# A change to a kernel

A Trainium2 kernel in Tile. Each change is traced through the code before it is run; then its result is given, and at the end why.

## The inputs

From the reference program:

~~~python
kernel_name = 'mk_decoder_preln_d1_seqx_r4_2af991'
~~~

The reference program's inputs, by name, type and shape:

~~~text
x: float32 [4, 512, 512]
ctx_2048: float32 [4, 64, 512]
L0_attn_Wq: float32 [2048, 512]
L0_attn_Wk: float32 [2048, 512]
L0_attn_Wv: float32 [2048, 512]
L0_attn_Wa: float32 [16, 512]
L0_attn_Wb: float32 [16, 512]
L0_attn_Wg: float32 [2048, 512]
L0_attn_Wo: float32 [512, 2048]
L0_attn_cw_q: float32 [2048, 4]
L0_attn_cb_q: float32 [2048]
L0_attn_cw_k: float32 [2048, 4]
L0_attn_cb_k: float32 [2048]
L0_attn_cw_v: float32 [2048, 4]
L0_attn_cb_v: float32 [2048]
L0_attn_A_log: float32 [16]
L0_attn_dt_bias: float32 [16]
L0_attn_norm_w: float32 [2048]
L0_xattn_Wq: float32 [512, 512]
L0_xattn_bq: float32 [512]
L0_xattn_Wkv: float32 [512, 1024]
L0_xattn_bkv: float32 [1024]
L0_xattn_Wp: float32 [512, 512]
L0_xattn_bp: float32 [512]
L0_ffn_ln1_w: float32 [512]
L0_ffn_ln2_w: float32 [512]
L0_ffn_wq: float32 [512, 2048]
L0_ffn_wk: float32 [512, 512]
L0_ffn_wv: float32 [512, 512]
L0_ffn_wo: float32 [2048, 512]
L0_ffn_qnorm_w: float32 [2048]
L0_ffn_knorm_w: float32 [512]
L0_ffn_router_w: float32 [512, 8]
L0_ffn_router_bias: float32 [8]
L0_ffn_wg: float32 [8, 512, 256]
L0_ffn_wu: float32 [8, 512, 256]
L0_ffn_wd: float32 [8, 256, 512]
~~~

## The kernel

This version passes the check below. Parts that the changes do not touch are left out, as marked.

~~~python
from contextlib import ExitStack
import numpy as np
import concourse.bass as bass
import concourse.tile as tile
from concourse import mybir
from concourse._compat import with_exitstack
F32 = mybir.dt.float32
AF = mybir.ActivationFunctionType
ALU = mybir.AluOpType
AX = mybir.AxisListType
PSUM = bass.MemoryType.PSUM
DRAM = bass.MemoryType.DRAM
P = 128
B, S, D = 4, 512, 512
NT = B * S // P
TB = S // P
KD = D // P
H1 = 16
HG = 2
NHG = H1 // HG
VD = H1 * P
M = 256
H2, HD2 = 16, 32
MAGIC = 1.5 * 2.0**23
H3, KV3, RD = 16, 4, 64
NE, NI = 8, 256
MASKED = -3.0e38
C_UP, C_LO, C_ONE, C_ID4, C_INV, N_TAB_A = 0, 1, 2, 3, 7, 15
C_ID, C_CAUSAL, C_ROPE, C_RANK, C_BEFORE, C_ONES, C_LIST, N_TAB = 0, 1, 2, 6, 7, 8, 9, 12
def _tables():
# ... lines 31 to 45 left out
    t[:, C_RANK, NE : 2 * NE] = np.arange(NE) * B * S
    t[:, C_RANK, 16 : 16 + NT] = c[:, :NT] * P + r
    t[:, C_RANK, 32:96] = np.arange(64)
    t[:, C_BEFORE] = r < c
# ... lines 50 to 55 left out
def row(ap, shape):
    return ap.partition_broadcast(shape[0])
@with_exitstack
def decoder(ctx: ExitStack, tc: tile.TileContext, a: dict, out: bass.AP):
# ... lines 60 to 62 left out
    const = ctx.enter_context(tc.tile_pool(name="const", bufs=1))
    tab = const.tile([P, C_LIST, P], F32, name="tab")
    nc.sync.dma_start(tab, a["tables"][:, 0:C_LIST, :])
    ident = tab[:, C_ID, :]
    mhalf = const.tile([P, 64], F32, name="mhalf")
    nc.vector.memset(mhalf, -0.5)
    def over(ap, n):
        return ap.unsqueeze(1).to_broadcast([P, n, ap.shape[1]])
    def along(ap, n):
        return ap.unsqueeze(2).to_broadcast([P, ap.shape[1], n])
    def rsqrt(dst, src, pool, add=0.0, mul=1.0):
        n = src.shape[1]
        t = pool.tile([P, 64], F32, name="rsq")
        nc.vector.tensor_scalar(t[:, :n], src, mul, add, ALU.mult, ALU.add)
        nc.gpsimd.tensor_tensor(dst, t[:, :n], mhalf[:, :n], ALU.pow)
    def layernorm(dst, src, pool):
        n = src.shape[1]
        mv = pool.tile([P, 4, 2], F32, name="ln_mv")
        for i in range(n):
            st = pool.tile([P, 6], F32, name="ln_st")
            nc.vector.bn_stats(st, src[:, i, :])
            nc.vector.bn_aggr(mv[:, i, :], st)
        rs = pool.tile([P, 4], F32, name="ln_rs")
        rsqrt(rs[:, :n], mv[:, :n, 1], pool, add=1e-5)
        for i in range(n):
            nc.vector.tensor_scalar(dst[:, i, :], src[:, i, :], mv[:, i, 0:1], rs[:, i : i + 1], ALU.subtract, ALU.mult)
    def chain(*gs):
        for g in gs:
            yield from g
    def run(*gs):
        for g in gs:
            for _ in g:
                pass
    def turns(*gs):
        gs = [(g, n) for g, n in gs if g is not None]
        while gs:
            left = []
            for g, n in gs:
                if all(next(g, gs) is not gs for _ in range(n)):
                    left.append((g, n))
            gs = left
            yield
    dram = ctx.enter_context(tc.tile_pool(name="dram", bufs=1, space=DRAM))
    x1d = dram.tile([NT, P, D], F32, name="x1d")
    with ExitStack() as st:
        keep = st.enter_context(tc.tile_pool(name="a_keep", bufs=1))
        wp = st.enter_context(tc.tile_pool(name="a_w", bufs=1))
        seq = st.enter_context(tc.tile_pool(name="a_seq", bufs=2))
        live = st.enter_context(tc.tile_pool(name="a_live", bufs=6))
        w2 = st.enter_context(tc.tile_pool(name="a_2", bufs=2))
        small = st.enter_context(tc.tile_pool(name="a_small", bufs=4))
        p_b = st.enter_context(tc.tile_pool(name="a_pb", bufs=4, space=PSUM))
        p_s = st.enter_context(tc.tile_pool(name="a_ps", bufs=2, space=PSUM))
        p_o = st.enter_context(tc.tile_pool(name="a_po", bufs=1, space=PSUM))
        tab_a = keep.tile([P, C_INV, P], F32, name="tab_a")
# ... lines 118 to 120 left out
        pp = keep.tile([P, 256], F32, name="pp")
# ... lines 122 to 125 left out
        wab = keep.tile([P, KD, 32], F32, name="wab")
        nc.sync.dma_start(wab, a["a_wab"])
        dtb = keep.tile([P, H1], F32, name="dtb")
        nc.sync.dma_start(dtb, row(a["a_dt"], [P, H1]))
        alog = keep.tile([P, H1], F32, name="alog")
        nc.sync.dma_start(alog, row(a["a_alog"], [P, H1]))
        nc.scalar.activation(alog, alog, AF.Exp)
        CH = 129 * P
        BLK = 32 * P + 32
        SLOTS = 3
        at_d = [dram.tile([HG * TB, CH], F32, name=f"at_d{n}") for n in range(SLOTS)]
        inv_d = [[dram.tile([HG * TB, CH], F32, name=f"{k}_d{n}") for k in "tx"] for n in range(2)]
        g_d = dram.tile([B, 2, H1 * TB, P], F32, name="g_d")
        r_d = [dram.tile([HG * TB, P], F32, name=f"r_d{n}") for n in range(SLOTS)]
        with tc.tile_pool(name="a_zero", bufs=1) as zp:
            zero = zp.tile([P, CH // P], F32, name="zero")
# ... lines 142 to 145 left out
        elim = [keep.tile([2 * HG * TB * 4] + s, F32, name=n) for n, s in (("iA", [32, 32]), ("iT", [32, 32]), ("iW", [256]))]
        Yd = [keep.tile([P, TB, 64], F32, name=f"Y{n}") for n in range(2)]
        for y in Yd:
            nc.gpsimd.memset(y, 0.0)
        def squares(d):
            return d[:, : P * P].rearrange("c (r t) -> r c t", r=P)
        def blocks(d):
            f = d.rearrange("c x -> (c x)").rearrange("(n x) -> n x", x=BLK)
            return f[:, : 32 * P].rearrange("n (r t) -> n r t", r=32)[:, :, 0:32]
        def chunks(t):
            return t.rearrange("p c j -> p (c j)")
        def scale(dst, src, by, p):
            for c in range(TB):
                nc.scalar.activation(dst[:, c, :], src[:, c, :], AF.Identity, scale=by[:, p * TB + c : p * TB + c + 1])
        seqs = {}
        def prologue(b):
            x = []
            for c in range(TB):
                t = w2.tile([P, D], F32, name="x_in")
# ... lines 165 to 169 left out
                if c == 0:
                    xnT = seq.tile([P, KD, S], F32, name="xnT")
                tp = p_b.tile([P, KD, P], F32, name="pb")
# ... lines 173 to 176 left out
            pab = p_b.tile([P, TB, 32], F32, name="pb")
# ... lines 178 to 180 left out
            g_a, lg, beta, gam, ngam, gend, gall = (seq.tile([P, H1, TB], F32, name=n) for n in ("g_a", "lg", "beta", "gam", "ngam", "gend", "gall"))
            nc.scalar.activation(beta, pab[:, :, 16:32].rearrange("p i h -> p h i"), AF.Sigmoid)
            nc.vector.tensor_tensor(g_a, pab[:, :, 0:16].rearrange("p i h -> p h i"), along(dtb, TB), ALU.add)
            y, z, w = (small.tile([P, H1, TB], F32, name=n, bufs=1) for n in ("sp_y", "sp_z", "sp_w"))
            nc.vector.scalar_tensor_tensor(y, g_a, -1.0, g_a, ALU.mult, ALU.min)
            nc.scalar.activation(y, y, AF.Exp)
            yield
# ... lines 188 to 197 left out
            nc.vector.tensor_scalar(y, y, 2.0, None, ALU.mult)
            nc.vector.scalar_tensor_tensor(y, g_a, 0.0, y, ALU.max, ALU.add)
            nc.vector.scalar_tensor_tensor(y, y, -1.0, along(alog, TB), ALU.mult, ALU.mult)
            nc.vector.tensor_scalar(lg, y, -200.0, None, ALU.max)
            yield
            lgf = lg.rearrange("p h i -> p (h i)")
            pg = p_b.tile([P, 3, H1 * TB], F32, name="pb")
            for n, m in enumerate((C_UP, C_LO, C_ONE)):
                nc.tensor.matmul(pg[:, n, :], tab_a[:, m, :], lgf, start=True, stop=True)
            for n, dst in enumerate((gam, gend, gall)):
                nc.scalar.activation(dst.rearrange("p h i -> p (h i)"), pg[:, n, :], AF.Exp)
            nc.vector.tensor_scalar(ngam, gam, -1.0, None, ALU.mult)
# ... lines 210 to 219 left out
            n2 = small.tile([P, H1, TB], mybir.dt.int32, name="n2", bufs=1)
# ... lines 221 to 224 left out
            tp = p_b.tile([H1 * TB, 2, P], F32, name="pb")
            nc.tensor.transpose(tp[:, 0, :], w.rearrange("p h i -> p (h i)"), ident)
            nc.tensor.transpose(tp[:, 1, :], gam.rearrange("p h i -> p (h i)"), ident)
            gr = small.tile([H1 * TB, 2, P], F32, name="gr", bufs=1)
# ... lines 229 to 236 left out
        def load_weights(m, *what):
            for n in what:
                if m < B * NHG:
                    t = wp.tile([P, KD, HG * P], F32, name=f"w{n}")
                    nc.sync.dma_start(t, a["a_w"][m % NHG][:, n])
                    weights[m, n] = t
        def conv(b, hg, p, m, wt, dst):
            h = hg * HG + p
            xnT = seqs[b][0]
            pj = p_b.tile([P, S], F32, name="pb")
# ... lines 247 to 254 left out
            ac = w2.tile([P, S], F32, name="cv", bufs=5)
# ... lines 256 to 264 left out
        def stage1(m):
# ... lines 266 to 269 left out
            def rows(n):
                ts = []
                for p in range(HG):
                    t = w2.tile([P, S], F32, name=f"row{n}")
                    nc.sync.dma_start(t, g_d[b, n, (hg * HG + p) * TB : (hg * HG + p + 1) * TB].rearrange("c t -> (c t)").partition_broadcast(P))
                    ts.append(t)
                return ts
            gb = rows(0)
            kT, kt = [], []
            ss = small.tile([P, HG * TB], F32, name="ss", bufs=2)
            for p in range(HG):
                t = live.tile([P, S], F32, name="kT")
# ... lines 282 to 285 left out
            for p in range(HG):
                tp = p_b.tile([P, TB, P], F32, name="pb")
                for c in range(TB):
                    nc.tensor.transpose(tp[:, c, :], kT[p][:, c * P : (c + 1) * P], ident)
                t = w2.tile([P, TB, P], F32, name="ktok")
                nc.scalar.copy(t, tp)
                kt.append(t)
                for c in range(TB):
                    junk = small.tile([P, P], F32, name="junk", bufs=2)
                    nc.scalar.activation(junk, tp[:, c, :], AF.Square, accum_out=ss[:, p * TB + c : p * TB + c + 1])
                yield
            rk, ee, ke = (small.tile([P, HG * TB], F32, name=n, bufs=2) for n in ("rk", "ee", "ke"))
            nr = small.tile([P, HG * TB], F32, name="nr", bufs=4)
# ... lines 299 to 306 left out
            for p in range(HG):
                e = w2.tile([P, TB, P], F32, name="em")
# ... lines 309 to 311 left out
            for p in range(HG):
                scale(em[p], em[p], ee, p)
                pk = p_b.tile([P, TB, P], F32, name="pb")
# ... lines 315 to 317 left out
                at = w2.tile([P, TB, P], F32, name="at")
# ... lines 319 to 324 left out
            for p in range(HG):
                q = w2.tile([P, S], F32, name="qh", bufs=2)
                yield from conv(b, hg, p, 0, wq, q)
                g = live.tile([P, S], F32, name="qg", bufs=4)
                nc.gpsimd.tensor_tensor(g, q, mb[p], ALU.mult)
                qg.append(g)
                t = w2.tile([P, S], F32, name="cv", bufs=5)
# ... lines 332 to 334 left out
                pq = p_b.tile([P, TB, P], F32, name="pb")
# ... lines 336 to 338 left out
                t = live.tile([P, TB, P], F32, name="pt", bufs=4)
# ... lines 340 to 343 left out
            pss = p_b.tile([P, HG * TB], F32, name="pb")
# ... lines 345 to 347 left out
            rq = small.tile([P, HG * TB], F32, name="rq", bufs=3)
# ... lines 349 to 352 left out
            for p in range(HG):
                t = live.tile([P, TB, P], F32, name="kdec", bufs=4)
# ... lines 355 to 360 left out
        def load_blocks(m):
            nb = HG * TB * 4
            A, T, W = (t[m % 2 * nb : (m % 2 + 1) * nb] for t in elim)
            nc.sync.dma_start(A, blocks(at_d[m % SLOTS]))
            inverses[m] = (A, T, W)
        def stage2_inverse(m):
            nb = HG * TB * 4
            A, T, W = inverses.pop(m)
            eng = nc.vector if m % 2 == 0 else nc.gpsimd
            ats = []
            for p in range(HG):
                cs = slice(p * TB, (p + 1) * TB)
                ao = w2.tile([P, TB, 2, 32], F32, name="ao", bufs=2)
                ah = w2.tile([P, TB, 64], F32, name="ah", bufs=2)
# ... lines 375 to 391 left out
            for p in range(HG):
                cs = slice(p * TB, (p + 1) * TB)
                t = w2.tile([P, TB, P], F32, name="T", bufs=2)
                x = w2.tile([P, TB, P], F32, name="X", bufs=4)
# ... lines 396 to 401 left out
        def stage2_values(m):
# ... lines 403 to 405 left out
            tp = p_b.tile([HG * TB, P], F32, name="pb")
            nc.tensor.transpose(tp, rq, ident)
            rr = small.tile([HG * TB, P], F32, name="rr", bufs=2)
# ... lines 409 to 411 left out
            for p in range(HG):
                t = yield from conv(b, hg, p, 2, wv, None)
                yield
                tp = p_b.tile([P, TB, P], F32, name="pb")
                for c in range(TB):
                    nc.tensor.transpose(tp[:, c, :], t[:, c * P : (c + 1) * P], ident)
                v = w2.tile([P, TB, P], F32, name="vn", bufs=4)
# ... lines 419 to 422 left out
            for p in range(HG):
                g = w2.tile([P, S], F32, name="gs", bufs=3)
# ... lines 425 to 428 left out
        def odd(t):
            return t.rearrange("p (b o j) -> p b o j", o=2, j=32)[:, :, 1, :]
        def even(t):
            return t.rearrange("p (b o j) -> p b o j", o=2, j=32)[:, :, 0, :]
        outs = {}
        def stage3(m):
# ... lines 435 to 439 left out
            for p in range(HG):
                py = p_b.tile([P, TB, 64], F32, name="pb")
# ... lines 442 to 446 left out
            for p in range(HG):
                pt_ = p_b.tile([P, TB, 32], F32, name="pb")
                for c in range(TB):
                    nc.tensor.matmul(pt_[0:32, c, :], Xs[p][:, c, 32:64], Yd[p][:, c, 0:32], start=True, stop=True)
                px = p_b.tile([P, TB, 64], F32, name="pb")
# ... lines 452 to 458 left out
            for p in range(HG):
                py = p_b.tile([P, TB, 64], F32, name="pb")
                for c in range(TB):
                    nc.tensor.matmul(py[64:128, c, :], ats[p][1][0:64, c, :], Ts[p][0:64, c, 0:64], start=True, stop=True)
                y = w2.tile([P, TB, 64], F32, name="Y6")
# ... lines 464 to 466 left out
            for p in range(HG):
                px = p_b.tile([P, TB, 64], F32, name="pb")
# ... lines 469 to 473 left out
            for p in range(HG):
                t = w2.tile([P, S], F32, name="rrow", bufs=2)
# ... lines 476 to 479 left out
            po = [p_o.tile([P, TB, P], F32, name=f"po{p}") for p in range(HG)]
            for c in range(TB):
                cs = slice(c * P, (c + 1) * P)
                rs = []
                for p in range(HG):
# ... lines 485 to 488 left out
                    pk = p_s.tile([P, P], F32, name="ps")
                    nc.tensor.matmul(pk, kT[p][:, cs], st_[p], start=True, stop=True)
                    r = small.tile([P, P], F32, name="r", bufs=3)
# ... lines 492 to 496 left out
                for p in range(HG):
                    pu = p_s.tile([P, P], F32, name="ps")
                    nc.tensor.matmul(pu, Xs[p][:, c, :], rs[p], start=True, stop=True)
                    u = small.tile([P, P], F32, name="u", bufs=4)
# ... lines 501 to 504 left out
                for p in range(HG):
                    h = hg * HG + p
                    if c < TB - 1:
                        pn = p_s.tile([P, P], F32, name="ps")
                        nc.tensor.matmul(pn, kd_[p][:, c, :], us[p], start=True, stop=True)
                        s_ = small.tile([P, P], F32, name="state", bufs=4)
# ... lines 511 to 522 left out
            if hg == 0:
                acc[b] = w2.tile([P, S], F32, name="acc", bufs=1)
            for p in range(HG):
                o_ = w2.tile([P, S], F32, name="og", bufs=2)
                nc.vector.scalar_tensor_tensor(o_, chunks(po[p]), nw[:, hg * HG + p : hg * HG + p + 1], gs[p], ALU.mult, ALU.mult)
                og.append(o_)
            for p in range(HG):
                sq = w2.tile([P, S], F32, name="cv", bufs=5)
# ... lines 531 to 538 left out
        def output(m):
            b, hg = divmod(m, NHG)
            og = outs.pop(m)
            wot = wp.tile([P, HG, D], F32, name="wot", bufs=2)
            nc.sync.dma_start(wot, a["a_wo"][hg])
            for c in range(TB):
                pw = p_b.tile([P, D], F32, name="pb")
                for p in range(HG):
                    nc.tensor.matmul(pw, og[p][:, c * P : (c + 1) * P], wot[:, p, :], start=p == 0, stop=p == HG - 1)
                if hg == 0:
                    xa[c] = w2.tile([P, D], F32, name="xa", bufs=4)
# ... lines 550 to 553 left out
            if hg == NHG - 1:
                pq = p_b.tile([P, TB], F32, name="pb")
                for c in range(TB):
                    nc.tensor.matmul(pq[:, c : c + 1], acc[b][:, c * P : (c + 1) * P], ones1, start=True, stop=True)
                rs = small.tile([P, TB], F32, name="a_rs")
                rsqrt(rs, pq, small, add=1e-6, mul=1.0 / VD)
                yield
                for c in range(TB):
                    xr = w2.tile([P, D], F32, name="x_in")
# ... lines 563 to 566 left out
        NP = B * NHG
# ... lines 568 to 570 left out
        for m in range(NP):
# ... lines 572 to 586 left out
            run(rest)
        run(output(NP - 1))
    x2d = dram.tile([NT, P, D], F32, name="x2d")
    x3d = dram.tile([NT, P, D], F32, name="x3d")
    CAP = B * S
    LISTS = NE * CAP + NE * P
    lists = dram.tile([LISTS, 2], F32, name="lists")
    nc.sync.dma_start(lists.rearrange("(p n) c -> p (n c)", p=P), a["tables"][:, C_LIST:N_TAB, :].rearrange("p a b -> p (a b)")[:, 0 : LISTS // P * 2])
    hd = dram.tile([CAP + P, D], F32, name="hd")
    acc = dram.tile([CAP + P, D], F32, name="acc")
    with ExitStack() as st:
        keep = st.enter_context(tc.tile_pool(name="b_keep", bufs=1))
        small = st.enter_context(tc.tile_pool(name="b_small", bufs=4))
        p_b = st.enter_context(tc.tile_pool(name="b_pb", bufs=3, space=PSUM))
        p_s = st.enter_context(tc.tile_pool(name="b_ps", bufs=2, space=PSUM))
        p_1 = st.enter_context(tc.tile_pool(name="b_p1", bufs=1, space=PSUM))
        wa = st.enter_context(tc.tile_pool(name="b_a", bufs=2))
        mid = st.enter_context(ExitStack())
        wq_ = mid.enter_context(tc.tile_pool(name="b_q", bufs=2))
        top = mid.enter_context(ExitStack())
        zero = wa.tile([P, 4, P], F32, name="eT", bufs=3).rearrange("p a b -> p (a b)")
# ... lines 608 to 610 left out
        x_keep = top.enter_context(tc.tile_pool(name="x_keep", bufs=1))
        wq = x_keep.tile([P, KD, D], F32, name="wq")
        nc.sync.dma_start(wq, a["b_wq"].rearrange("(k p) c -> p k c", p=P))
        wpj = x_keep.tile([P, KD, D], F32, name="wpj")
        nc.sync.dma_start(wpj, a["b_wp"].rearrange("(k p) c -> p k c", p=P))
        def rows(pool, n, src, w):
            t = pool.tile([P, w], F32, name=n)
            nc.sync.dma_start(t, row(a[src], [P, w]))
            return t
# ... lines 620 to 622 left out
        rw = keep.tile([P, KD, NE], F32, name="rw")
        nc.sync.dma_start(rw, a["d_rw"].rearrange("(k p) e -> p k e", p=P))
        prep = ExitStack()
        w1 = prep.enter_context(tc.tile_pool(name="b_1", bufs=1))
        w2 = prep.enter_context(tc.tile_pool(name="b_prep", bufs=1))
        wkv = w1.tile([P, KD, 2 * D], F32, name="wkv")
        nc.sync.dma_start(wkv, a["b_wkv"].rearrange("(k p) c -> p k c", p=P))
        bk = w1.tile([P, D], F32, name="bk")
        nc.sync.dma_start(bk, row(a["b_bk"], [P, D]))
        bv = w1.tile([P, KD], F32, name="bv")
        nc.sync.dma_start(bv, a["b_bv"])
        def transposed(src, pool, name, bufs=2):
            tp = p_b.tile([P, KD, P], F32, name="pb")
            for kd in range(KD):
                nc.tensor.transpose(tp[:, kd, :], src[:, kd * P : (kd + 1) * P], ident)
            t = pool.tile([P, KD, P], F32, name=name, bufs=bufs)
            nc.scalar.copy(t, tp)
            return t
        def quantised(dst, src, n, width):
            s = small.tile([P, H2], F32, name="fq_s")
            r = small.tile([P, H2], F32, name="fq_r")
            v = src.rearrange("p (n w) -> p n w", n=n)
            o = dst.rearrange("p (n w) -> p n w", n=n)
            nc.vector.tensor_reduce(s[:, :n], v, AX.X, ALU.max, apply_absolute_value=True)
            nc.vector.tensor_scalar(s[:, :n], s[:, :n], 1.0 / 127.0, 1e-8, ALU.mult, ALU.max)
            nc.vector.reciprocal(r[:, :n], s[:, :n])
            nc.vector.tensor_tensor(o, v, along(r[:, :n], width), ALU.mult)
            nc.vector.tensor_scalar(dst, dst, MAGIC, MAGIC, ALU.add, ALU.subtract)
            nc.vector.tensor_scalar(dst, dst, 127.0, -127.0, ALU.min, ALU.max)
            nc.gpsimd.tensor_tensor(o, o, along(s[:, :n], width), ALU.mult)
        ctxT = w1.tile([P, KD, M], F32, name="ctxT")
        for kt in range(2):
            c = w2.tile([P, D], F32, name="xn")
# ... lines 656 to 658 left out
        x_kT = x_keep.tile([P, KD, M], F32, name="x_kT")
        x_val = x_keep.tile([P, 2, D], F32, name="x_val")
        for kt in range(2):
            pk = p_b.tile([P, D], F32, name="pb")
            for kd in range(KD):
                nc.tensor.matmul(pk, ctxT[:, kd, kt * P : (kt + 1) * P], wkv[:, kd, 0:D], start=kd == 0, stop=kd == KD - 1)
            k = w2.tile([P, D], F32, name="xn")
            nc.vector.tensor_tensor(k, pk, bk, ALU.add)
            kq = w2.tile([P, D], F32, name="qq")
            quantised(kq, k, H2, HD2)
            t = transposed(kq, w2, "xT", bufs=1)
            nc.vector.tensor_copy(x_kT[:, :, kt * P : (kt + 1) * P], t)
        for c in range(KD):
            pv = p_b.tile([P, D], F32, name="pb")
            for kd in range(KD):
                nc.tensor.matmul(pv[:, :M], wkv[:, kd, D + c * P : D + (c + 1) * P], ctxT[:, kd, :], start=kd == 0, stop=kd == KD - 1)
            v = w2.tile([P, D], F32, name="xn")
            nc.vector.tensor_scalar(v[:, :M], pv[:, :M], bv[:, c : c + 1], None, ALU.add)
            vq = w2.tile([P, D], F32, name="qq")
            quantised(vq[:, :M], v[:, :M], 1, M)
            tp = p_b.tile([P, KD, P], F32, name="pb")
            for kt in range(2):
# ... lines 681 to 683 left out
        w2 = top.enter_context(tc.tile_pool(name="b_x", bufs=2))
        SC2 = 1.0 / P
        def rms(src, n, w2):
            ss = small.tile([P, 1], F32, name="rms_s")
            junk = w2.tile([P, D], F32, name="junk", bufs=1)
            nc.scalar.activation(junk, src, AF.Square, accum_out=ss)
            r = small.tile([P, 1], F32, name="rms_r")
            rsqrt(r, ss, small, add=1e-6, mul=1.0 / n)
            return r
        def rope(t, n, c):
            u = t.rearrange("p (h d) -> p h d", h=n)
            ang = tab[:, C_ROPE + c, :]
            t1 = wq_.tile([P, 4, RD], F32, name="rope_c")
            t2 = wq_.tile([P, 4, RD], F32, name="rope_s")
            hd = RD // 2
            nc.gpsimd.tensor_tensor(t2[:, :n, 0:hd], u[:, :, hd:RD], over(ang[:, RD : RD + hd], n), ALU.mult)
            nc.gpsimd.tensor_tensor(t2[:, :n, hd:RD], u[:, :, 0:hd], over(ang[:, RD + hd : 2 * RD], n), ALU.mult)
            nc.vector.tensor_tensor(t1[:, :n, :], u[:, :, 0:RD], over(ang[:, 0:RD], n), ALU.mult)
            nc.vector.tensor_tensor(u[:, :, 0:RD], t1[:, :n, :], t2[:, :n, :], ALU.add)
        def idle(n):
            for _ in range(n):
                yield
        hTs = {}
        def cross(i):
            xi = w2.tile([P, D], F32, name="xi")
            nc.sync.dma_start(xi, x1d[i])
            yield
            xn = w2.tile([P, D], F32, name="xn", bufs=1)
            layernorm(xn.unsqueeze(1), xi.unsqueeze(1), small)
            yield
            xT = transposed(xn, w2, "xT")
            yield
            pq = p_b.tile([P, D], F32, name="pb")
            for kd in range(KD):
                nc.tensor.matmul(pq, xT[:, kd, :], wq[:, kd, :], start=kd == 0, stop=kd == KD - 1)
            q = w2.tile([P, D], F32, name="xq", bufs=1)
            nc.vector.tensor_tensor(q, pq, bq, ALU.add)
            yield
            nc.scalar.mul(q, q, float(1.0 / np.sqrt(np.float32(HD2))))
            qq = w2.tile([P, D], F32, name="qq", bufs=1)
            quantised(qq, q, H2, HD2)
            yield
            yield
            qT = transposed(qq, w2, "x_qT", bufs=1)
            yield
            ssum = small.tile([P, H2], F32, name="ssum", bufs=2)
            pa = p_1.tile([P, D], F32, name="pa")
            def weighted(e, hs):
                tp = p_b.tile([P, 4, P], F32, name="pb")
                for n in range(2):
                    for kt in range(2):
                        nc.tensor.transpose(tp[:, 2 * n + kt, :], e[:, n, kt * P : (kt + 1) * P], ident)
                eT = w2.tile([P, 4, P], F32, name="x_eT")
                nc.vector.tensor_scalar(eT, tp, MAGIC, None, ALU.subtract)
                yield
                for n, h in enumerate(hs):
                    for kt in range(2):
                        nc.tensor.matmul(pa[:, h * HD2 : (h + 1) * HD2], eT[:, 2 * n + kt, :], x_val[:, kt, h * HD2 : (h + 1) * HD2], start=kt == 0, stop=kt == 1)
            before = None
            for n in range(0, H2, 2):
                hs = (n // 8 * 8 + n // 2 % 4, n // 8 * 8 + n // 2 % 4 + 4)
                ps = p_1.tile([P, 2, M], F32, name="x_ps")
                for m, h in enumerate(hs):
                    r = slice(h % 4 * HD2, (h % 4 + 1) * HD2)
                    nc.tensor.matmul(ps[:, m, :], qT[r, h // 4, :], x_kT[r, h // 4, :], start=True, stop=True)
                nm = small.tile([P, 2], F32, name="nm")
                nc.vector.tensor_reduce(nm, ps, AX.X, ALU.max, negate=True)
                e = w2.tile([P, 2, M], F32, name="x_e")
                for m, h in enumerate(hs):
                    nc.scalar.activation(e[:, m, :], ps[:, m, :], AF.Exp, bias=nm[:, m : m + 1], accum_out=ssum[:, h : h + 1])
                ef = e.rearrange("p n m -> p (n m)")
# ... lines 755 to 763 left out
            at = w2.tile([P, D], F32, name="xn", bufs=1)
            nc.vector.tensor_tensor(at.rearrange("p (h d) -> p h d", h=H2), pa.rearrange("p (h d) -> p h d", h=H2), along(ssum, HD2), ALU.mult)
            yield
            aT = transposed(at, w2, "xT")
            yield
            pw = p_b.tile([P, D], F32, name="pb")
            for kd in range(KD):
                nc.tensor.matmul(pw, aT[:, kd, :], wpj[:, kd, :], start=kd == 0, stop=kd == KD - 1)
            x2 = w2.tile([P, D], F32, name="x2", bufs=1)
            nc.vector.tensor_tensor(x2, pw, bp, ALU.add)
            nc.gpsimd.tensor_tensor(x2, x2, xi, ALU.add)
            nc.sync.dma_start(x2d[i], x2)
            yield
            x3 = w2.tile([P, D], F32, name="x3", bufs=1)
            layernorm(x3.unsqueeze(1), x2.unsqueeze(1), small)
            nc.sync.dma_start(x3d[i], x3)
            yield
            r = rms(x3, D, w2)
            h = w2.tile([P, D], F32, name="xn", bufs=1)
            nc.vector.scalar_tensor_tensor(h, x3, r, ln1, ALU.mult, ALU.mult)
            yield
            hTs[i] = transposed(h, wq_, "hT", bufs=2)
            yield
        kv, qs = {}, {}
        chunk_q = [(a["c_wk"], 0), (a["c_wv"], 0)] + [(a["c_wq"], g * D) for g in range(4)]
        ahead_q, ahead_o = [], []
        NQ, NO = 2 * len(chunk_q), H3 // 2
        def load_q():
            n = pieces[0] % NQ
            w, c0 = chunk_q[n // 2]
            if pieces[0] < NQ * NT:
                t = wq_.tile([P, KD // 2, D], F32, name="c_q", bufs=4)
                nc.sync.dma_start(t, w[n % 2 * (D // 2) : (n % 2 + 1) * (D // 2), c0 : c0 + D].rearrange("(k p) c -> p k c", p=P))
                ahead_q.append(t)
            pieces[0] += 1
        def load_o():
            n = pieces[1] % NO
            if pieces[1] < NO * NT:
                t = wa.tile([P, 2, D], F32, name="c_o", bufs=3)
                nc.sync.dma_start(t, a["c_wo"][n * 2 * P : (n + 1) * 2 * P].rearrange("(k p) c -> p k c", p=P))
                ahead_o.append(t)
            pieces[1] += 1
        pieces = [0, 0]
        for _ in range(4):
            load_q()
        for _ in range(3):
            load_o()
        def qkv(i):
            c = i % TB
            hT = hTs.pop(i)
            def project():
                pj = p_b.tile([P, D], F32, name="pb")
                for kd in range(KD):
                    if kd % 2 == 0:
                        w = ahead_q.pop(0)
                    nc.tensor.matmul(pj, hT[:, kd, :], w[:, kd % 2, :], start=kd == 0, stop=kd == KD - 1)
                    if kd % 2:
                        load_q()
                return pj
            def channels(t, dst):
                tp = p_b.tile([P, 4, P], F32, name="pb")
                for n in range(4):
                    nc.tensor.transpose(tp[:, n, :], t[:, n * P : (n + 1) * P], ident)
                nc.scalar.copy(dst, tp)
            kT, val = (wa.tile([P, KV3, P], F32, name=n, bufs=TB + 1) for n in ("kT", "val"))
            kv[i] = (kT, val)
            pk = project()
            rk = rms(pk, KV3 * P, wq_)
            kk = wq_.tile([P, KV3 * P], F32, name="kk", bufs=1)
            nc.vector.scalar_tensor_tensor(kk, pk, rk, kw, ALU.mult, ALU.mult)
            yield
            rope(kk, KV3, c)
            pv = project()
            nc.scalar.copy(val.rearrange("p g d -> p (g d)"), pv)
            yield
            channels(kk, kT)
            sq = small.tile([P, 4], F32, name="sq")
            before = None
            qT = []
            for g in range(4):
                pq = project()
                junk = wq_.tile([P, D], F32, name="junk", bufs=1)
                nc.scalar.activation(junk, pq, AF.Square, accum_out=sq[:, g : g + 1])
                q = wq_.tile([P, D], F32, name="q")
                nc.vector.tensor_tensor(q, pq, qw[:, g * D : (g + 1) * D], ALU.mult)
                rope(q, 4, c)
                yield
                if before is not None:
                    qT.append(wa.tile([P, 4, P], F32, name="qT", bufs=6))
                    channels(before, qT[-1])
                    yield
                before = q
            rq = small.tile([P, 1], F32, name="rq")
            nc.vector.tensor_reduce(rq, sq, AX.X, ALU.add)
            rsqrt(rq, rq, small, add=1e-6 / SC2, mul=1.0 / (H3 * P) / SC2)
            yield
            qT.append(wa.tile([P, 4, P], F32, name="qT", bufs=6))
            channels(before, qT[-1])
            qs[i] = (qT, rq)
        def attention(i):
            c = i % TB
            tiles = [kv[k] for k in range(i - c, i + 1)]
            nk = (c + 1) * P
            qT, rq = qs.pop(i)
            oT = wa.tile([P, H3, P], F32, name="oT", bufs=1)
            both = 2 if c < 2 else 1
            def scores(g, out):
                e = [wa.tile([P, S], F32, name="e", bufs=8) for _ in range(4)]
                es = small.tile([P, 4], F32, name="es")
                nm = small.tile([P, 4], F32, name="nm")
                for n in range(0, 4, both):
                    ps = p_s.tile([P, both, S // both], F32, name="ps")
                    for m in range(both):
                        for k, (kT, _) in enumerate(tiles):
                            nc.tensor.matmul(ps[:, m, k * P : (k + 1) * P], qT[g][:, n + m, :], kT[:, g, :], start=True, stop=True)
                    diag = ps[:, :, nk - P : nk]
                    nc.vector.tensor_tensor(diag, diag, over(tab[:, C_CAUSAL, :], both), ALU.add)
                    nc.vector.tensor_reduce(nm[:, n : n + both], ps[:, :, :nk], AX.X, ALU.max, negate=True)
                    nc.vector.tensor_scalar(nm[:, n : n + both], nm[:, n : n + both], rq, None, ALU.mult)
                    for m in range(both):
                        nc.scalar.activation(e[n + m][:, :nk], ps[:, m, :nk], AF.Exp, bias=nm[:, n + m : n + m + 1], scale=rq, accum_out=es[:, n + m : n + m + 1])
                    yield
                nc.vector.reciprocal(es, es)
                for n in range(4):
                    nc.vector.tensor_scalar(e[n][:, :nk], e[n][:, :nk], es[:, n : n + 1], None, ALU.mult)
                out.append(e)
                yield
            def values(g, e):
                po = p_1.tile([P, 4, P], F32, name="po")
                for k, (_, val) in enumerate(tiles):
                    tp = p_b.tile([P, 4, P], F32, name="pb")
                    for n in range(4):
                        nc.tensor.transpose(tp[:, n, :], e[n][:, k * P : (k + 1) * P], ident)
                    eT = wa.tile([P, 4, P], F32, name="eT", bufs=3)
                    nc.scalar.copy(eT, tp)
                    yield
                    nc.tensor.matmul(po, val[:, g, :], eT, start=k == 0, stop=k == c)
                nc.vector.tensor_copy(oT[:, 4 * g : 4 * g + 4, :], po)
                yield
            es = []
            yield from scores(0, es)
            for g in range(4):
                if g < 3:
                    yield from scores(g + 1, es)
                yield from values(g, es.pop(0))
            x3 = wa.tile([P, D], F32, name="x3_in")
            nc.sync.dma_start(x3, x3d[i])
            pw = p_1.tile([P, D], F32, name="po")
            for h in range(0, H3, 2):
                w = ahead_o.pop(0)
                for m in range(2):
                    nc.tensor.matmul(pw, oT[:, h + m, :], w[:, m, :], start=h + m == 0, stop=h + m == H3 - 1)
                load_o()
                if h % 4:
                    yield
            nc.vector.tensor_tensor(x3, pw, x3, ALU.add)
            xs[i] = x3
        xs = {}
        lgt = keep.tile([P, NT, NE], F32, name="lgt")
        count = keep.tile([P, NE], F32, name="count")
        nc.vector.memset(count, 0.0)
        token = tab[:, C_RANK, 16 : 16 + NT]
        rank_row, first_row = tab[:, C_RANK, 0:NE], tab[:, C_RANK, NE : 2 * NE]
        def rest_of(i):
            x1 = xs.pop(i)
            x2 = wa.tile([P, D], F32, name="x2_in", bufs=1)
            nc.sync.dma_start(x2, x2d[i])
            ss = small.tile([P, 1], F32, name="rms_s")
            h = wa.tile([P, D], F32, name="h2", bufs=1)
            nc.scalar.activation(h, x1, AF.Square, accum_out=ss)
            r = small.tile([P, 1], F32, name="rms_r")
            rsqrt(r, ss, small, add=1e-6, mul=1.0 / D)
            nc.vector.scalar_tensor_tensor(h, x1, r, ln2, ALU.mult, ALU.mult)
            nc.sync.dma_start(hd[i * P : (i + 1) * P], h)
            nc.gpsimd.tensor_tensor(x2, x2, x1, ALU.add)
            nc.sync.dma_start(acc[i * P : (i + 1) * P], x2)
            yield
            hT = transposed(h, wa, "eT", bufs=3)
            yield
            pl = p_b.tile([P, NE], F32, name="pb")
            for kd in range(KD):
                nc.tensor.matmul(pl, hT[:, kd, :], rw[:, kd, :], start=kd == 0, stop=kd == KD - 1)
            nc.vector.tensor_copy(lgt[:, i, :], pl)
            yield
        def route(i0, n):
            shape = [P, n, NE]
            flat = lambda t: t.rearrange("p n e -> p (n e)")
            sig, key, w = (small.tile(shape, F32, name=k, bufs=1) for k in ("r_sig", "r_key", "r_w"))
            hot = [small.tile(shape, F32, name=f"r_hot{k}", bufs=1) for k in range(2)]
            m = small.tile([P, n], F32, name="r_m", bufs=1)
            nc.scalar.activation(sig, lgt[:, i0 : i0 + n, :], AF.Sigmoid)
            nc.vector.tensor_tensor(key, sig, over(rb, n), ALU.add)
            for k in range(2):
                nc.vector.tensor_reduce(m, key, AX.X, ALU.max)
                nc.vector.tensor_tensor(hot[k], key, along(m, NE), ALU.is_equal)
                nc.vector.tensor_tensor(hot[k], hot[k], over(rank_row, n), ALU.mult)
                nc.vector.tensor_reduce(m, hot[k], AX.X, ALU.max)
                nc.vector.tensor_tensor(hot[k], hot[k], along(m, NE), ALU.is_equal)
                if k == 0:
                    nc.vector.scalar_tensor_tensor(key, hot[0], MASKED, key, ALU.mult, ALU.add)
            nc.vector.tensor_tensor(key, hot[0], hot[1], ALU.add)
            yield
            pl = p_b.tile([P, n + 1, NE], F32, name="pb")
            for t in range(n):
                nc.tensor.matmul(pl[:, t, :], tab[:, C_BEFORE, :], key[:, t, :], start=True, stop=t == 0)
                for u in range(t):
                    nc.tensor.matmul(pl[:, t, :], tab[:, C_ONES, :], key[:, u, :], start=False, stop=u == t - 1)
            for t in range(n):
                nc.tensor.matmul(pl[:, n, :], tab[:, C_ONES, :], key[:, t, :], start=t == 0, stop=t == n - 1)
            nc.vector.tensor_tensor(w, key, sig, ALU.mult)
            nc.vector.tensor_reduce(m, w, AX.X, ALU.add)
            nc.vector.reciprocal(m, m)
            nc.vector.tensor_tensor(w, w, along(m, NE), ALU.mult)
            base = small.tile([P, NE], F32, name="r_base", bufs=1)
            nc.vector.tensor_tensor(base, count, first_row, ALU.add)
            yield
            nc.vector.tensor_tensor(sig, pl[:, 0:n, :], over(base, n), ALU.add)
            nc.vector.tensor_tensor(count, count, pl[:, n, :], ALU.add)
            place = small.tile([P, n, 2], mybir.dt.int32, name="r_place", bufs=1)
            entry = small.tile([P, n, 2, 2], F32, name="r_entry", bufs=1)
            for k in range(2):
                nc.vector.tensor_tensor(key, hot[k], sig, ALU.mult)
                nc.vector.tensor_reduce(m, key, AX.X, ALU.add)
                nc.vector.tensor_copy(place[:, :, k], m)
                nc.vector.tensor_copy(entry[:, :, k, 0], token[:, i0 : i0 + n])
                nc.vector.tensor_tensor(key, hot[k], w, ALU.mult)
                nc.vector.tensor_reduce(entry[:, :, k, 1], key, AX.X, ALU.add)
            for t in range(n):
                for k in range(2):
                    nc.gpsimd.indirect_dma_start(
                        lists[:, :],
                        bass.IndirectOffsetOnAxis(place[:, t, k : k + 1].bitcast(mybir.dt.uint32), 0),
                        entry[:, t, k, :],
                        None,
                        bounds_check=LISTS - 1,
                    )
                yield
        run(cross(0))
        run(turns((cross(1), 2), (qkv(0), 1)))
        for i in range(NT):
            rest = []
            if i > 0:
                rest.append((rest_of(i - 1), 1))
            if i in (4, 8, 12):
                rest.append((chain(idle(3), route(i - 4, 4)), 1))
            if i == NT - 1:
                rest.append((chain(idle(3), route(12, 3)), 1))
            if i + 1 < NT:
                rest.append((qkv(i + 1), 1))
            if i + 2 < NT:
                rest.append((cross(i + 2), 2))
            rest = turns(*rest)
            for _ in attention(i):
                next(rest, None)
            run(rest)
            if i == NT - 3:
                top.close()
            if i == NT - 2:
                mid.close()
                we = st.enter_context(tc.tile_pool(name="d_w", bufs=1))
                w_gu = we.tile([P, NE, KD, 2, NI], F32, name="w_gu")
                w_d = we.tile([P, NE, NI // P, D], F32, name="w_d")
                for e in range(NE):
                    nc.sync.dma_start(w_gu[:, e, :, 0, :], a["d_wg"][e].rearrange("(k p) c -> p k c", p=P))
                    nc.sync.dma_start(w_gu[:, e, :, 1, :], a["d_wu"][e].rearrange("(k p) c -> p k c", p=P))
                    nc.sync.dma_start(w_d[:, e, :, :], a["d_wd"][e].rearrange("(k p) c -> p k c", p=P))
        run(rest_of(NT - 1), route(NT - 1, 1))
        NBLK = 2 * CAP // P + NE - 1
        nb, end = small.tile([P, NE], F32, name="nb"), small.tile([P, NE], F32, name="end")
# ... lines 1033 to 1036 left out
        past = small.tile([P, NBLK, NE], F32, name="past", bufs=1)
        blk = tab[:, C_RANK, 32 : 32 + NBLK]
        nc.vector.tensor_tensor(past, along(blk, NE), over(end, NBLK), ALU.is_ge)
        be, bs = small.tile([P, NBLK], F32, name="be", bufs=1), small.tile([P, NBLK], F32, name="bs", bufs=1)
# ... lines 1041 to 1046 left out
        mine = small.tile([P, 1], F32, name="mine", bufs=1)
        nc.vector.tensor_reduce(mine, bs, AX.X, ALU.add)
        at = small.tile([P, 1], mybir.dt.int32, name="at", bufs=1)
        nc.vector.tensor_copy(at, mine)
        both_ = wa.tile([P, 4, P], F32, name="qT", bufs=6).rearrange("p a b -> p (a b)")[:, 0 : 2 * P]
# ... lines 1052 to 1057 left out
        )
        nc.vector.tensor_scalar(be, be, float(NE - 1), None, ALU.min)
        who = small.tile([P, NBLK], mybir.dt.int32, name="who", bufs=1)
        nc.vector.tensor_copy(who, be)
        pe = p_b.tile([P, 2, NBLK], F32, name="pb")
        for k in range(2):
            nc.tensor.transpose(pe[:, k, :], both_[0:NBLK].rearrange("p (s c) -> p c s", c=2)[:, k, :], ident[0:NBLK, 0:NBLK])
        who_ = small.tile([P, NBLK], mybir.dt.int32, name="tok", bufs=1)
        nc.vector.tensor_copy(who_, pe[:, 0, :])
        weight = small.tile([P, NBLK], F32, name="weight", bufs=1)
        nc.vector.tensor_copy(weight, pe[:, 1, :])
        rows_of, experts = {}, {}
        def where(b):
            return bass.IndirectOffsetOnAxis(who_[:, b : b + 1].bitcast(mybir.dt.uint32), 0)
        def fetch_rows(b):
            t = wa.tile([P, 4, P], F32, name="qT", bufs=6)
            nc.gpsimd.indirect_dma_start(t.rearrange("p a b -> p (a b)"), None, hd[:, :], where(b), bounds_check=CAP + P - 1)
            rows_of[b] = t
        def expert_of(b):
            if b % 13 == 0:
                _, vs = nc.values_load_multi_w_load_instructions(
                    who[0:1, b : b + 13],
                    engines=[mybir.EngineType.PE],
                    min_val=0,
                    max_val=NE - 1,
                    skip_runtime_bounds_check_because="a count of at most 8, clamped to 7 above",
                )
                for n, v in enumerate(vs):
                    experts[b + n] = v
            return experts[b]
        hTs, acts = {}, {}
        def turned(b):
            t = rows_of.pop(b)
            tp = p_b.tile([P, KD, P], F32, name="pb")
            for kd in range(KD):
                nc.tensor.transpose(tp[:, kd, :], t[:, kd, :], ident)
            hTs[b] = wa.tile([P, KD, P], F32, name="eT", bufs=3)
            nc.vector.tensor_copy(hTs[b], tp)
        def gate_up(b):
            hT = hTs.pop(b)
            e = expert_of(b)
            pg = p_s.tile([P, 2, NI], F32, name="ps")
            for kd in range(KD):
                nc.tensor.matmul(pg, hT[:, kd, :], w_gu[:, bass.ds(e, 1), kd, :, :], start=kd == 0, stop=kd == KD - 1)
            sg = wa.tile([P, 4, P], F32, name="kT", bufs=TB + 1).rearrange("p a b -> p (a b)")[:, 0:NI]
            nc.scalar.activation(sg, pg[:, 0, :], AF.Silu)
            nc.vector.tensor_tensor(sg, sg, pg[:, 1, :], ALU.mult)
            acts[b] = sg
        def down(b):
            sg = acts.pop(b)
            tp = p_b.tile([P, NI // P, P], F32, name="pb")
            for k in range(NI // P):
                nc.tensor.transpose(tp[:, k, :], sg[:, k * P : (k + 1) * P], ident)
            aT = wa.tile([P, S], F32, name="e", bufs=8)
            nc.scalar.copy(aT[:, 0:NI], tp.rearrange("p a b -> p (a b)"))
            yield
            py = p_1.tile([P, D], F32, name="po")
            for k in range(NI // P):
                nc.tensor.matmul(py, aT[:, k * P : (k + 1) * P], w_d[:, bass.ds(experts[b], 1), k, :], start=k == 0, stop=k == NI // P - 1)
            y = wa.tile([P, 4, P], F32, name="val", bufs=TB + 1).rearrange("p a b -> p (a b)")
# ... lines 1118 to 1125 left out
        for b in range(NBLK):
            d = down(b)
            if b + 1 < NBLK:
                gate_up(b + 1)
            next(d)
            if b + 2 < NBLK:
                turned(b + 2)
            run(d)
            if b + 4 < NBLK:
                fetch_rows(b + 4)
        nc.sync.dma_start(out, acc[0:CAP])
_OUT = (B, S, D)
def _layouts(i):
    def A(v):
        return np.ascontiguousarray(np.asarray(v))
# ... lines 1141 to 1163 left out
def _program(arrays):
    import concourse.bacc as bacc
    nc = bacc.Bacc("TRN2", target_bir_lowering=False, num_devices=1)
    aps = {
        n: nc.dram_tensor(f"in_{n}_dram", v.shape, mybir.dt.from_np(v.dtype), kind="ExternalInput").ap()
        for n, v in arrays.items()
    }
    o = nc.dram_tensor("out_0_dram", (B * S, D), F32, kind="ExternalOutput").ap()
    with tile.TileContext(nc) as tc:
        decoder(tc, aps, o)
    return nc
def kernel(**inputs):
    from concourse.bass_utils import run_bass_kernel_spmd as run
    arrays = _layouts(inputs)
    nc = _program(arrays)
    r = run(nc, [{f"in_{n}_dram": v for n, v in arrays.items()}], core_ids=[0])
    return r.results[0]["out_0_dram"].reshape(_OUT)
~~~

## The check

Each version is built for the chip and then run in the instruction-level simulator with its race detector on. The run must end, and the outputs must be finite and agree with the reference within bounds. A version can fail by a data race, a semaphore race, a deadlock, NaN or inf, wrong values, a read of memory that it has not written, or a refusal by the build. The simulator fills memory that was never written with NaN and refuses most reads of bytes that still belong to an earlier tile. Tile gives a tile its slot at its first write; tiles of one tag take their slots in the order in which the code first writes them, while other ready work may be reordered; a deadlock over slots is found when the kernel is built.

## Change 1, to the kernel above

~~~diff
--- before.py
+++ after.py
@@ -89,6 +89,21 @@
     def chain(*gs):
         for g in gs:
             yield from g
+    steps = {}
+    def weave(*gs):
+        todo = []
+        for n, (g, kind) in enumerate(gs):
+            todo.append([0.0, 1.0 / steps.get(kind, 12), n, g, kind, 0])
+        while todo:
+            t = min(todo)
+            try:
+                next(t[3])
+                t[5] += 1
+                t[0] += t[1]
+            except StopIteration:
+                steps[t[4]] = max(t[5], 1)
+                todo.remove(t)
+            yield
     def run(*gs):
         for g in gs:
             for _ in g:
@@ -703,7 +718,7 @@
         def idle(n):
             for _ in range(n):
                 yield
-        hTs = {}
+        hTs, x2s = {}, {}
         def cross(i):
             xi = w2.tile([P, D], F32, name="xi")
             nc.sync.dma_start(xi, x1d[i])
@@ -720,11 +735,10 @@
             nc.vector.tensor_tensor(q, pq, bq, ALU.add)
             yield
             nc.scalar.mul(q, q, float(1.0 / np.sqrt(np.float32(HD2))))
-            qq = w2.tile([P, D], F32, name="qq", bufs=1)
-            quantised(qq, q, H2, HD2)
-            yield
-            yield
-            qT = transposed(qq, w2, "x_qT", bufs=1)
+            quantised(q, q, H2, HD2)
+            yield
+            yield
+            qT = transposed(q, w2, "x_qT", bufs=1)
             yield
             ssum = small.tile([P, H2], F32, name="ssum", bufs=2)
             pa = p_1.tile([P, D], F32, name="pa")
@@ -773,14 +787,18 @@
             nc.vector.tensor_tensor(x2, pw, bp, ALU.add)
             nc.gpsimd.tensor_tensor(x2, x2, xi, ALU.add)
             nc.sync.dma_start(x2d[i], x2)
-            yield
+            x2s[i] = x2
+        def norms(i):
+            x2 = x2s.pop(i)
             x3 = w2.tile([P, D], F32, name="x3", bufs=1)
             layernorm(x3.unsqueeze(1), x2.unsqueeze(1), small)
             nc.sync.dma_start(x3d[i], x3)
             yield
             r = rms(x3, D, w2)
-            h = w2.tile([P, D], F32, name="xn", bufs=1)
+            yield
+            h = w2.tile([P, D], F32, name="h3", bufs=1)
             nc.vector.scalar_tensor_tensor(h, x3, r, ln1, ALU.mult, ALU.mult)
+            yield
             yield
             hTs[i] = transposed(h, wq_, "hT", bufs=2)
             yield
@@ -999,26 +1017,22 @@
                     )
                 yield
         run(cross(0))
-        run(turns((cross(1), 2), (qkv(0), 1)))
+        run(weave((chain(norms(0), qkv(0)), "first"), (cross(1), "cross")))
         for i in range(NT):
-            rest = []
-            if i > 0:
-                rest.append((rest_of(i - 1), 1))
+            streams = [(attention(i), f"attention{i % TB}")]
             if i in (4, 8, 12):
-                rest.append((chain(idle(3), route(i - 4, 4)), 1))
-            if i == NT - 1:
-                rest.append((chain(idle(3), route(12, 3)), 1))
+                streams.append((chain(rest_of(i - 1), route(i - 4, 4)), "route"))
+            elif i == NT - 1:
+                streams.append((chain(rest_of(i - 1), route(12, 3)), "route"))
+            elif i > 0:
+                streams.append((rest_of(i - 1), "rest_of"))
             if i + 1 < NT:
-                rest.append((qkv(i + 1), 1))
+                streams.append((chain(norms(i + 1), qkv(i + 1)), "qkv"))
             if i + 2 < NT:
-                rest.append((cross(i + 2), 2))
-            rest = turns(*rest)
-            for _ in attention(i):
-                next(rest, None)
-            run(rest)
-            if i == NT - 3:
+                streams.append((cross(i + 2), "cross"))
+            run(weave(*streams))
+            if i == NT - 2:
                 top.close()
-            if i == NT - 2:
                 mid.close()
                 we = st.enter_context(tc.tile_pool(name="d_w", bufs=1))
                 w_gu = we.tile([P, NE, KD, 2, NI], F32, name="w_gu")
~~~

### Trace

1. Hunks in order.
 - `steps` and `weave` are added: a Python-level interleaver with no tiles.
 - `x2s = {}` is added.
 - In `cross`, tag `qq` (2 KiB, b_x pool) goes, and `quantised(q, q, H2, HD2)` works in place on tag `xq`.
 - `cross` ends after `x2s[i] = x2`. A new `norms(i)` takes over the x3/rms/hT tail, with `h` on a new tag `h3` (2 KiB, bufs=1) instead of `xn`, and with extra yields.
 - The main loop uses `weave`, `route` is chained behind `rest_of`, and `top.close()` moves from i = NT-3 to i = NT-2.

2. Does `weave` itself run correctly? Entries are `[pos, step, n, g, kind, count]`. `min(todo)` compares pos, then step, then n, which is unique, so generators are never compared. `todo.remove(t)` distinguishes by n as well. `run(weave(...))` exhausts every stream, so `xs[i]`, `qs[i+1]` and `x2s` are set when an iteration ends. Every stream starts at pos 0.0, and a stream that has stepped has pos > 0, so each one takes its first step before any takes its second.

3. In-place quantisation. `quantised` reads `v` in the absolute-max reduce and then runs `tensor_tensor(o, v, along(r...), ALU.mult)` with o and v the same bytes, each element read and written at its own position. The VectorE page of the Trainium skill warns about partial overlap in two-port modes; here the overlap is exact, and `tensor_tensor` has no two-port mode. The original q is not needed later, since `transposed(q, w2, "x_qT", bufs=1)` wants the quantised one. The GpSimd multiply has SBUF operands only. The values are as before.

4. Space: `qq` at bufs=1 is 512 fp32 = 2048 bytes per partition in b_x, and `h3` at bufs=1 is 2048 bytes in the same pool. Net growth is zero. The `qq` and `xn` of b_prep belong to another pool.

5. Who writes x2 before `norms` reads it? `run(cross(0))` sets `x2s[0]`. The second call weaves `chain(norms(0), qkv(0))` with `cross(1)`, which sets `x2s[1]`. At i = 0, `norms(1)` pops it and `cross(2)` sets `x2s[2]`. At i = 7, `norms(8)` uses what `cross(8)` left at i = 6. At i = 13, `cross(15)` runs; at i = 14, `norms(15)`. At i = 15 neither exists. No key is missed.

6. Is `x2` at bufs=1 a slot deadlock? x2(i+1) outlives `cross(i+1)`, and `cross(i+2)` writes the same tag in the same weave that holds `norms(i+1)`. The last readers of x2(i+1) are the `layernorm(x3..., x2...)` instructions, all traced in `norms`' first step. By step 2 that is issued in the first round, when `cross(i+2)` has only loaded `xi`. The new x2 write is in `cross`'s last segment, many yields later. The release therefore always precedes the next allocation in trace order. In the opening weave, kind "first" and kind "cross" tie at 1/12, and n = 0 goes first anyway. Closed.

7. Other single-buffer tags in `norms`: `x3` is read by the layernorm's DMA, `rms` and `h`, all inside one `norms`, and the next `norms` is an iteration later. `h3` is read by `transposed(h, wq_, "hT", bufs=2)`, likewise within one `norms`. The b_x `junk` is used there alone. `xn` is now used only by `cross`, for the first layernorm output and then `at`, in sequence; moving h to `h3` is what keeps `norms(i+1)` and `cross(i+2)` off a common one-slot tag.

8. `rms_r` now crosses a yield: `r = rms(x3, D, w2)`, `yield`, then h reads r. The tag has 4 slots in `small`. The concurrent user is `rest_of`, which consumes its own within one step; `qkv` is behind `norms` in the chain. At most two are held.

9. `eT` (3 slots): `rest_of` writes hT on it, yields, then reads it for `pl`. `rest_of` has 3 yields against attention's 24 (c = 0) to 44 (c = 3), so many attention eT tiles may now come between. Can the slots run out? hT holds one; each attention eT is read by the `po` matmul one step later, needing no `pb` slot, so two slots recycle. Slots come from a free pool at first write, so hT blocks none of them. `pl`'s `pb` slot then comes from tp tiles that have drained into eT. No cycle forms.

10. `pb` (3 slots): `route` holds `pl` across a yield, now during several attention steps. Its readers need `sig`, `base` and `count`, none behind `pb`; two slots remain. The accumulators `po` and `pa` are in their own banks, so interleaved groups do not clear one another's written-bits.

11. `qT` (6 slots): attention(i) holds four, and `qkv(i+1)` writes four. The third needs scores(0) finished, the fourth scores(1). The chain has 5 yields in `norms` and 10 in `qkv`; the third qT comes in about step 14. On first encounter attention has rate 1/12: at i = 2 with `qkv` at 1/15, attention has then made about 11 steps, and scores(0) plus scores(1) take 5+5 = 10. At i = 0 both are at 1/12, and scores need 3+3 = 6 of about 13. From i = 4 on attention is near its end by then. `scores` uses no `pb`, so even a late one could not be blocked by the waiting copy.

12. `kT`/`val` (5 slots): at i = 3 tiles 0..3 are held and tile 4 takes the fifth. At i = 4 attention uses tile 4 only. `x3_in` (2 slots): `rest_of(i-1)` reads x1 entirely in its first step, before attention(i)'s end allocates. `nm` (4 slots): attention holds one over a `scores`, and `cross` recycles the others.

13. DRAM order: `x3d[i+1]` is written by `norms(i+1)` and read by attention(i+1) in the next iteration; `x2d` likewise precedes `rest_of`. At i = 4, `route(0, 4)` follows `rest_of(3)` in the chain, so `lgt` 0..3 are written. At i = 15, `rest_of(14)` precedes `route(12, 3)`; the last `route(15, 1)` stays after `rest_of(15)`.

14. Pool closing: is b_x used after `top.close()`? `norms(15)`, the last user, runs at i = 14 = NT-2 and finishes in `run(weave(...))` before the close. `top` is nested in `mid`, closes first, and `d_w` opens after both, as the space needs. Nothing was allocated between i = 13 and i = 14 that relied on the earlier close.

15. Left-out lines of `cross` (755 to 763) contain the head-pair yields; only their count affects the rates, and steps 6 and 11 do not depend on it. Weighing: no fault found. The riskiest new access is the read of one-slot `x2` across generators, closed by `todo.append([0.0, ...])`, which gives every stream its first step before any second. The forecast is that this version will pass.

Verdict before the run: it passes the check (chance of passing: 87 in 100).

### Result

The version passed the check.

## Why change 1 passed

A near version read memory that it had not written, or went out of bounds:

~~~text
RuntimeError: Attempt to read data for sbuf tensor lgt_17702 (id: 3065) accessed memory that's potentially conflicting with
  - tab_a_92 (line 132, id: 8)
~~~

From that version to this one:

~~~diff
--- before.py
+++ after.py
@@ -94,5 +94,5 @@
         todo = []
         for n, (g, kind) in enumerate(gs):
-            todo.append([0.0, 1.0 / steps.get(kind, 30), n, g, kind, 0])
+            todo.append([0.0, 1.0 / steps.get(kind, 12), n, g, kind, 0])
         while todo:
             t = min(todo)
@@ -1021,10 +1021,10 @@
         for i in range(NT):
             streams = [(attention(i), f"attention{i % TB}")]
-            if i > 0:
+            if i in (4, 8, 12):
+                streams.append((chain(rest_of(i - 1), route(i - 4, 4)), "route"))
+            elif i == NT - 1:
+                streams.append((chain(rest_of(i - 1), route(12, 3)), "route"))
+            elif i > 0:
                 streams.append((rest_of(i - 1), "rest_of"))
-            if i in (4, 8, 12):
-                streams.append((chain(idle(3), route(i - 4, 4)), "route"))
-            if i == NT - 1:
-                streams.append((chain(idle(3), route(12, 3)), "route"))
             if i + 1 < NT:
                 streams.append((chain(norms(i + 1), qkv(i + 1)), "qkv"))
~~~

The easiest break was the read of `lgt` by `route`. `rest_of(i - 1)` writes `lgt[:, i - 1, :]` in its third segment, and `route(i - 4, 4)` opens with a Sigmoid over four tiles, that one included. The old lockstep `turns` made `idle(3)` enough. `weave` paces each stream by its own length, so counted idle steps order nothing. `chain(rest_of(i - 1), route(i - 4, 4))` does: the write is issued first, and Tile then orders the read after it.

The near version kept `idle(3)` in a separate stream. At i = 4, `rest_of` had been measured at 3 steps, so its third segment stood at position 2/3. `route`, unmeasured at 1/30, reached its Sigmoid at 3/30 and read `lgt` tile 3 before any write. The message fits: the read of `lgt` met bytes last held by `tab_a`, a tile of the closed first part. The message does not name the tile index; i = 4 is likely, as the first trip with a `route`. The changed default rate is not the cure: at 1/12 the read would stand at 3/12, still before 2/3 (not run).

The rule comes from the code and the message: a read issued before its write has no writer to wait for.

On a chip. No chip run of this version is shown, and a pass in the simulator leaves that open.

The trace in hindsight. The forecast was right. Step 13 decided it: `route(0, 4)` follows `rest_of(3)` in the chain, so tiles 0 to 3 of `lgt` are written, and the same holds for `rest_of(14)` and `route(12, 3)`. Recounted: attention yields 24 at c = 0 and 44 at c = 3; `norms` has 5 yields and `qkv` 10; the third `qT` falls in segment 14, with 11 attention steps made at i = 2. The closing step ranked `x2` as riskiest, while the near version broke at `lgt`. The pass settles the slot doubts of steps 6 and 9 to 12 for the build. Step 15 set aside the left-out yields in `cross`.

To carry over. When a lockstep interleaver is replaced by one that paces streams by length, check every pair of streams where one reads a tile the other writes: padding with idle steps no longer orders them, while chaining them does.
